# A change to a kernel

A Trainium2 kernel in raw Bass. Each change is traced through the code before it is run; then its result is given, and at the end why.

## The inputs

The reference program's inputs, by name, type and shape:

~~~text
x: float32 [4, 512, 512]
ctx_2048: float32 [4, 512, 512]
mask_BxS2_bk0: bool [4, 512]
L0_attn_in_proj_w: float32 [2320, 512]
L0_attn_out_proj_w: float32 [512, 1024]
L0_attn_D: float32 [16]
L0_attn_dt_bias: float32 [16]
L0_attn_A_log: float32 [16]
L0_attn_bnorm_w: float32 [128]
L0_attn_cnorm_w: float32 [128]
L0_attn_ln_w: float32 [512]
L0_attn_ln_b: float32 [512]
L0_ffn_W_r: float32 [512, 1]
L0_ffn_b_r: float32 [1]
L0_ffn_W1: float32 [512, 2048]
L0_ffn_b1: float32 [2048]
L0_ffn_W2: float32 [2048, 512]
L0_ffn_b2: float32 [512]
L0_ffn_position_ids: int32 [4, 1024]
L0_ffn_cache_position: int32 [1024]
L1_attn_weight_qkv: float32 [768, 512]
L1_attn_weight_proj: float32 [512, 512]
L1_ffn_w1: float32 [1408, 512]
L1_ffn_w2: float32 [512, 1408]
L1_ffn_w3: float32 [1408, 512]
~~~

## The kernel

This version passes the check below. Parts that the changes do not touch are left out, as marked.

~~~python
from contextlib import ExitStack
import numpy as np
import concourse.bass as bass
from concourse import mybir
# ... lines 5 to 16 stand in the diff
TPB = SEQ // P
KD = D // P
EPS = 1e-5
DI, DS, NH, HD = 1024, 128, 16, 64
DPROJ = 2 * DI + 2 * DS + NH
HG = 4
NG = NH // HG
SLOTS = 128
DFF = 2048
KF = DFF // P
WCHUNKS = 3
AH, AKV, AHD = 16, 4, 32
R = AH // AKV
AGS = (R + 2) * AHD
QKV = AKV * AGS
SCALE = float(D) ** -0.5
ASCALE = float(AHD) ** -0.5
HID = 1408
KH = HID // P
ABS, QUARTERS = 8, 4
MAGIC = 1.5 * 2.0 ** 23
FP8_MAX = 448.0
HANDED_ON = {"squared": ("bc_squared", NT), "d_mean": ("bc_turned", NT), "e_mean": ("bcT_ready", NT),
             "f_mean": ("pair_done", NT), "e_normal": ("cb_ready", NT), "f_centred": ("sums_done", NT),
             "f_scale": ("ex_ready", NT), "f_rounded": ("y_skip", NT), "h_scale": ("x_scaled", NT),
             "h_rounded": ("out_done", NT), "h_gain": ("bc_scaled", NT), "v_ready": ("y_done", 2 * NT),
             "q_step": ("y_gated", 2 * NT), "u_mean": ("y_turned", 2 * NT), "v_mean": ("y_added", 2 * NT)}
class Waits:
    def __init__(self, engine, sig):
        self.engine, self.sig, self.seen = engine, sig, {}
    def wait_ge(self, name, count):
        if self.seen.get(name, 0) < count:
            self.engine.wait_ge(self.sig(name), count + HANDED_ON.get(name, (name, 0))[1])
            self.seen[name] = count
class Steps:
    def __init__(self):
        self.n = 0
    def next(self):
        self.n += 1
# ... lines 56 to 60 left out
        self.of, self.let_go = {}, {}
# ... lines 62 to 66 left out
        self.of[key] = self.banks[at]
        long, after = self.held[key[0]]
# ... lines 69 to 73 left out
class Region:
    def __init__(self, nc, start, end):
        self.nc, self.at, self.end = nc, start, end
    def room(self, shape, dt):
        size = SIZE[dt]
# ... lines 79 to 81 left out
    def one(self, name, shape, dt=F32):
        at, self.at = self.at, self.at + self.room(shape, dt)
        assert self.at <= self.end, (name, self.at, self.end)
        return self.nc.alloc_sbuf_tensor_at(name, list(shape), dt, offset=at)
    def ring(self, name, count, shape, dt=F32):
        return [self.one(f"{name}_{n}", shape, dt) for n in range(count)]
def decoder_kernel(nc, x_in, ctx_in, ctxT_in, mask_in, win_in, wout_in, d_in, dtb_in, alog_in, bw_in, cw_in,
                   lnw_in, lnb_in, wr_in, br_in, w1_in, b1_in, w2_in, b2_in, wqkv_in, wproj_in,
                   f1_in, f2_in, f3_in, out):
    with ExitStack() as top:
        signals = {}
        def sig(name):
            name = HANDED_ON.get(name, (name, 0))[0]
            if name not in signals:
                signals[name] = top.enter_context(nc.semaphore(name))
            return signals[name]
# ... lines 98 to 131 left out
        land_at = [ph.at]
        da_hi, da_lo = (ph.ring(n, 4, [P, HG // 2, P], F32R) for n in ("da_hi", "da_lo"))
        land_at.append(ph.at)
        wgt = ph.ring("wgt", NG, [P, HG, P])
        land_at.append(ph.at)
        y = ph.ring("y", 2, [P, DI])
        land_at.append(ph.at)
        yT_hi, yT_lo = ph.one("yT_hi", [P, DI], F32R), ph.one("yT_lo", [P, DI], F32R)
        off = ph.one("off", [P, 512])
        state = ph.one("state", [P, DI])
        land = [Region(nc, at, top_end).one(f"land_{n}", [P, KD * 512]) for n, at in enumerate(land_at)]
        cuts = [(2 * DI, DPROJ), (DI, DI + 512), (DI + 512, 2 * DI), (0, 512), (512, DI)]
        todo = [(win_hi[:, :, a:b], win_lo[:, :, a:b], win_in[:, :, a:b], b - a) for a, b in cuts]
        todo += [(wout_hi[:, a:a + KD, :], wout_lo[:, a:a + KD, :], wout_in[:, a:a + KD, :], D)
                 for a in range(0, DI // P, KD)]
        NP = len(todo)
        lands = [0, 1, 2, 3, 1, 2, 3]
        rounds = [lands[:n].count(lands[n]) for n in range(NP)]
        groups = [(0, 0, 1), (0, 1, TPB)] + [(b, 0, TPB) for b in range(1, BATCH)]
        def group_of(i):
            return min(i, 1) if i < TPB else i // TPB + 1
        def piece_view(n):
            return land[lands[n]][:, 0:KD * todo[n][3]].rearrange("p (k n) -> p k n", k=KD)
        def heads(ap, a, b):
            return ap[:, a:b].unsqueeze(2).broadcast_to([P, b - a, HD])
        def by_head(ap):
            return ap.rearrange("p (h d) -> p h d", d=HD)
        def order_of(m):
            b, c = divmod(m, TPB)
            return 3 * b + c - 1, 3 * b + c
        rt = Region(nc, fixed.at, top_end)
        gathered_hi, gathered_lo = (rt.one(n, [P, KD, BATCH * SLOTS], F32R) for n in ("gathered_hi", "gathered_lo"))
        place_start = rt.at
        place = rt.ring("place", BATCH, [P, SEQ])
        route = rt.ring("route", BATCH, [P, 8, TPB])
        place_end = rt.at
        b1, b2 = rt.one("b1", [P, KF]), rt.one("b2", [P, D])
        spare_end = rt.at
        in_win = (win_end - rt.at) // (KD * SEQ * SIZE[F32])
# ... lines 171 to 179 stand in the diff
        wchunk = [chunk_place.ring(f"wchunk{m}", WCHUNKS, [P, D]) for m in range(2)]
        qtmp_start = chunks_start - 2 * SEQ * SIZE[F32]
        qtmp = Region(nc, qtmp_start, chunks_start).one("qtmp", [P, 2 * SEQ])
        ph = Region(nc, rt.at, qtmp_start)
        ctx = ph.ring("ctx", 2, [P, TPB, D])
        mk = ph.ring("mk", 2, [P, SEQ], U8)
        hide = ph.ring("hide", 2, [P, SEQ])
        wr, br = ph.one("wr", [P, D]), ph.one("br", [P, 1])
        before = ph.one("before", [P, P])
        count = ph.one("count", [P, SLOTS])
        tops = ph.one("tops", [P, BATCH])
        b_mv = ph.ring("b_mv", 2, [P, 8])
        c_mv = ph.ring("c_mv", 2, [P, 8])
        b_squares = ph.one("b_squares", [P, D], BF16)
        b_u, b_uT = ph.ring("b_u", 2, [P, D]), ph.ring("b_uT", 2, [P, D])
        sc = ph.ring("sc", 3, [P, SEQ])
        pT = ph.ring("pT", 2, [P, SEQ])
        sm = ph.ring("sm", 3, [P, 6])
        u3 = ph.ring("u3", 2, [P, TPB, D])
        wrow, spare = ph.one("wrow", [P, SEQ]), ph.one("spare", [P, SEQ])
        pick = ph.one("pick", [P, TPB, SLOTS])
        ph = Region(nc, rt.at, qtmp_start)
        blk_start = ph.at
        half_hi, half_lo = ([ph.ring(f"{n}{m}", 2, [P, D], F32R) for m in range(2)] for n in ("half_hi", "half_lo"))
        c_h = ph.ring("c_h", 2, [P, BATCH * SLOTS])
        hT_hi, hT_lo = (ph.ring(n, 2, [P, BATCH * SLOTS], F32R) for n in ("hT_hi", "hT_lo"))
        stage = ph.one("stage", [P, KD * HID])
        wqkv_start = ph.at
        wqkv = ph.one("wqkv", [P, KD, QKV])
        wqkv_end = ph.at
        absd = ph.one("absd", [P, KD * HID // ABS])
        stages = [first_stage, stage, stage]
        blk_place = Region(nc, blk_start, wqkv_start)
        blk = blk_place.ring("blk", BATCH, [P, D])
        blk_end = blk_place.at
        wqkv_hi = Region(nc, fixed.at, place_start).one("wqkv_hi", [P, KD, QKV], F32R)
        wqkv_lo = Region(nc, wqkv_start, wqkv_end).one("wqkv_lo", [P, KD, QKV], F32R)
        late = [Region(nc, place_start, place_end), Region(nc, blk_start, blk_end)]
        half_start = wqkv_start - KD * HID * SIZE[F32] // 2
        after_ternary = [Region(nc, half_start, wqkv_start)]
        work = [Region(nc, fixed.at + KD * QKV * SIZE[F32R], place_start), Region(nc, place_end, spare_end),
                Region(nc, wqkv_end, qtmp_start), Region(nc, blk_end, half_start), Region(nc, qtmp_start, top_end)]
        wproj = work[3].one("wproj", [P, KD, D])
        def spread(name, number, shape, dt=F32, parts=work):
            made = []
            for k in range(number):
                part = next(p for p in parts if p.end - p.at >= Region.room(p, shape, dt) or p is parts[-1])
                made.append(part.one(f"{name}_{k}", shape, dt))
# ... lines 228 to 244 left out
        g = spread("g", 1, [P, HID], parts=late)[0]
        hqT = spread("hqT", 1, [P, HID], BF16, parts=late)[0]
        f_h = spread("f_h", 1, [P, HID], parts=late)[0]
        fq = spread("fq", 2, [P, D], BF16, parts=late)
        fqT = spread("fqT", 1, [P, D], BF16, parts=after_ternary)[0]
        hq = spread("hq", 2, [P, HID], BF16)
        order = [s * TPB + j for j in range(TPB) for s in range(BATCH)]
        parts = [(0, 512), (512, 1024), (1024, HID)]
# ... lines 253 to 279 left out
        def tensor_program(e):
# ... lines 281 to 430 left out
            def turn_p(i):
                bank = banks.claim(w, ("p", i), "pT_ready", i + 1)
                w.wait_ge("exped", i + 1)
                turn(bank, sc[i % 3], TPB, ident).then_inc(sig("p_turned"), 1)
# ... lines 435 to 450 left out
            def spread_tops(n):
                b, c = divmod(n, TPB)
                if c:
                    return
                w.wait_ge("tops_made", b + 1)
                e.transpose(banks.of["limits", b][:, P:P + KD * KD], tops[0:KD * KD, b:b + 1].broadcast_to([KD * KD, P]),
                            ident[0:KD * KD, 0:KD * KD]).then_inc(sig("limits_turned"), 1)
            def spread_weights(n):
                b, c = divmod(n, TPB)
                if c < TPB - 1:
                    return
                bank = banks.claim(w, ("row", b), "route_kept", 3 * b + 1)
                w.wait_ge("weighed", b + 1)
                for c in range(TPB):
                    made = e.transpose(bank[:, c * P:(c + 1) * P], route[b][:, 2, c:c + 1].broadcast_to([P, P]),
                                       ident[:])
                made.then_inc(sig("route_turn"), 1)
            def positions(n):
                b, c = divmod(n, TPB)
                if c < TPB - 1:
                    return
                bank = banks.claim(w, ("pos", b), "route_step", 7 * b + 6)
                w.wait_ge("consts", 10)
                w.wait_ge("route_step", 7 * b + 5)
                e.matmul(bank[:, 0:TPB], before[:], route[b][:, 4, :], start=True, stop=False)
                e.matmul(bank[:, 0:TPB], ones[:], route[b][:, 5, :], start=False, stop=True).then_inc(
                    sig("route_turn"), 1)
            def gather(n):
                b, c = divmod(n, TPB)
                if c < TPB - 1:
                    return
                bank = banks.claim(w, ("rows", b), "gathered_lo", b + 1)
                w.wait_ge("picked", b + 1)
                for k in range(KD):
                    made = product(bank[:, k * P:(k + 1) * P],
                                   [(u3[b % 2][:, c, k * P:(k + 1) * P], pick[:, c, :]) for c in range(TPB)])
                made.then_inc(sig("route_turn"), 1)
            def turn_pick(n):
                b, c = divmod(n, TPB)
                if c < TPB - 1:
                    return
                bank = banks.claim(w, ("place", b), "route_kept", 3 * b + 3)
# ... lines 493 to 515 stand in the diff
            banks.use([n for n in range(8) if banks.banks[n] not in accs])
            def ffn_up(f):
                bank = banks.claim(w, ("up", f), "hT_hi", f + 1)
                w.wait_ge("gathered_lo", BATCH)
                w.wait_ge("half_lo_0", f + 1)
                hi, lo = half_hi[0][f % 2], half_lo[0][f % 2]
                pairs = []
                for k in range(KD):
                    cols = slice(k * P, (k + 1) * P)
                    pairs += thrice(hi[:, cols], lo[:, cols], gathered_hi[:, k, :], gathered_lo[:, k, :])
                product(bank[:], pairs).then_inc(sig("up_done"), 1)
            def ffn_down(f):
                w.wait_ge("hT_lo", f + 1)
                w.wait_ge("half_lo_1", f + 1)
                for b in range(BATCH):
                    slots = slice(b * SLOTS, (b + 1) * SLOTS)
                    made = product(accs[b][:], thrice(hT_hi[f % 2][:, slots], hT_lo[f % 2][:, slots],
                                                      half_hi[1][f % 2][:], half_lo[1][f % 2][:]),
                                   start=f == 0, stop=f == KF - 1)
                made.then_inc(sig("down_done"), 1)
            def ternary_total(n):
                bank = banks.claim(w, ("total", n), "total_kept", n + 1)
                w.wait_ge("abs_summed", ABS * (n + 1))
                e.matmul(bank[:, 0:ABS], ones[:], abs_sum[:], start=True, stop=True).then_inc(sig("totalled"), 1)
            ffn_up(0)
            for f in range(KF):
                if f in (0, 6, 13):
                    ternary_total((0, 6, 13).index(f))
                if f + 1 < KF:
                    ffn_up(f + 1)
                ffn_down(f)
            def scatter(n):
                i = order[n]
                b, c = divmod(i, TPB)
                bank = banks.claim(w, ("scatter", n), "x_routed", n + 1)
                w.wait_ge("blk_ready", b + 1)
                e.matmul(bank[:], place[b][:, c * P:(c + 1) * P], blk[b][:], start=True, stop=True).then_inc(
                    sig("scattered"), 1)
            def turn_du(n):
# ... lines 555 to 589 left out
            def f_up(n):
                for p, (a, b) in enumerate(parts):
                    bank = banks.claim(w, ("g", n, p), "g_ready", 3 * n + p + 1)
                    w.wait_ge("fq_turned", 16 * n + 16)
                    w.wait_ge("ternary", 3 * QUARTERS)
                    product(bank[:, 0:b - a], [(fqT[:, k * P:(k + 1) * P], f1[:, k, a:b]) for k in range(KD)]
                            ).then_inc(sig("g_done"), 1)
                    bank = banks.claim(w, ("h", n, p), "h_ready", 3 * n + p + 1)
                    product(bank[:, 0:b - a], [(fqT[:, k * P:(k + 1) * P], f3[:, k, a:b]) for k in range(KD)]
                            ).then_inc(sig("h_done"), 1)
            def f_down(n):
                bank = banks.claim(w, ("down", n), "x_done", n + 1)
                w.wait_ge("hq_turned", 16 * n + 16)
                product(bank[:], [(hqT[:, k * P:(k + 1) * P], f2[:, k, :]) for k in range(KH)]).then_inc(
                    sig("f_done"), 1)
            banks.use(range(8))
            for n in range(NT + 5):
                t0, t1, t2, t3, t4, t5 = (n - lag if 0 <= n - lag < NT else None for lag in range(6))
# ... lines 608 to 620 left out
                if t3 is not None:
                    turn_eu(t3)
                if t5 is not None:
                    f_down(t5)
                if t4 is not None:
                    f_up(t4)
        def vector_program(e):
# ... lines 628 to 641 left out
            def normal(i):
# ... lines 643 to 646 left out
                e.tensor_scalar(un[:], x[i][:], a_mv[b % 2][:, c, 0:1], a_rs[b % 2][:, 2, c:c + 1],
                                ALU.subtract, ALU.mult).then_inc(sig("u_ready"), 1)
# ... lines 649 to 656 left out
            def low_uT(i):
                w.wait_ge("uT_hi", i + 1)
                e.tensor_tensor(a_uT_lo[i % 2][:].rearrange("p k n -> p (k n)"), un[:],
                                a_uT_hi[i % 2][:].bitcast(F32).rearrange("p k n -> p (k n)"),
                                ALU.subtract).then_inc(sig("uT_lo"), 1)
            def low_piece(n):
                w.wait_ge("win_hi", n + 1)
                hi, lo, _, _ = todo[n]
                e.tensor_tensor(lo, piece_view(n), hi.bitcast(F32), ALU.subtract).then_inc(sig("win_lo"), 1)
# ... lines 666 to 728 left out
            def gate_y(m, n):
# ... lines 730 to 735 left out
                part = y[m % 2][:, cols]
                e.tensor_tensor(part, part, banks.of["y", m, n][:], ALU.add).then_inc(sig("y_added"), 1)
                w.wait_ge("z_ready", 2 * m + 2)
                w.wait_ge("y_added", 2 * m + n + 1)
                e.tensor_tensor(part, part, zs[m % 2][:, cols], ALU.mult).then_inc(sig("y_gated"), 1)
            def gate_z(i, n):
                part = zs[i % 2][:, n * 512:(n + 1) * 512]
                w.wait_ge("z_tanh", 2 * i + n + 1)
                e.scalar_tensor_tensor(out=part, in0=part, scalar=1.0, in1=banks.of["proj_z", i, 3 + n][:],
# ... lines 745 to 754 left out
            def add_state(m):
# ... lines 756 to 759 left out
                for n in range(2):
                    bank, part = banks.of["state", m, n], state[:, n * 512:(n + 1) * 512]
                    w.wait_ge("state_done", 2 * si + n + 1)
                    if c:
                        w.wait_ge("state_decayed", 2 * b + c)
                        e.tensor_tensor(part, part, bank[:], ALU.add).then_inc(sig("state_ready"), 1)
                    else:
                        if b:
                            w.wait_ge("off_done", 6 * b)
                        e.tensor_copy(part, bank[:]).then_inc(sig("state_ready"), 1)
            def low_yT(k, n):
                cols = slice(n * 512, (n + 1) * 512)
                w.wait_ge("yT_hi", 2 * k + n + 1)
                e.tensor_tensor(yT_lo[:, cols], banks.of["yT", k, n][:], yT_hi[:, cols].bitcast(F32),
                                ALU.subtract).then_inc(sig("yT_lo"), 1)
# ... lines 775 to 856 left out
            def to_fp8(val, tmp, done, n):
# ... lines 858 to 867 left out
                e.tensor_tensor(val, val, tmp, ALU.subtract).then_inc(sig(done), 1)
# ... lines 869 to 950 left out
            def low_gathered(n):
                b, c = divmod(n, TPB)
                if c < TPB - 1:
                    return
                slots = slice(b * SLOTS, (b + 1) * SLOTS)
                w.wait_ge("route_kept", 3 * b + 2)
                e.tensor_tensor(gathered_lo[:, :, slots], banks.of["rows", b][:].rearrange("p (k s) -> p k s", k=KD),
                                gathered_hi[:, :, slots].bitcast(F32), ALU.subtract).then_inc(sig("gathered_lo"), 1)
# ... lines 959 to 973 left out
            def memory_scales(n):
                b, c = divmod(n, TPB)
                if c:
                    return
                _, safe, inv, deq = (bscale[:, b, n, :] for n in range(4))
                w.wait_ge("limits_turned", 2 * b + 2)
                e.tensor_scalar(safe, banks.of["limits", b][:, P:P + KD * KD], 1e-6, None, ALU.max).then_inc(
                    sig("scale_step"), 1)
                w.wait_ge("scale_step", 3 * b + 1)
                e.tensor_scalar(deq, safe, 1.0 / FP8_MAX, None, ALU.mult)
                e.reciprocal(inv, safe).then_inc(sig("scale_step"), 1)
                w.wait_ge("scale_step", 3 * b + 2)
                e.tensor_scalar(inv, inv, FP8_MAX, None, ALU.mult).then_inc(sig("scale_step"), 1)
            def memory_magic(b, n):
                part = wq[:, b].rearrange("p k n -> p (k n)")[:, n * 2 * SEQ:(n + 1) * 2 * SEQ]
                w.wait_ge("q_step", 4 * (2 * b + n) + 1)
                e.tensor_scalar(qtmp[:].bitcast(U32), part.bitcast(U32), 0x7F800000, None, ALU.bitwise_and).then_inc(
                    sig("vector_step"), 1)
                w.wait_ge("vector_step", own.next())
                e.tensor_scalar(qtmp[:], qtmp[:], 2.0 ** -6, 1.5 * 2.0 ** 20, ALU.max, ALU.mult).then_inc(
                    sig("fp8_magic"), 1)
            def quantise(n, half):
                b, c = divmod(n, TPB)
                if c == TPB - 1 and b < BATCH - 1:
                    memory_magic(b, half)
            w.wait_ge("x_mixed", NT)
            def low_half(m, f):
                w.wait_ge(f"half_hi_{m}", f + 1)
                e.tensor_tensor(half_lo[m][f % 2][:], wchunk[m][f % WCHUNKS][:], half_hi[m][f % 2][:].bitcast(F32),
                                ALU.subtract).then_inc(sig(f"half_lo_{m}"), 1)
            def ternary_scale(n):
                w.wait_ge("totalled", n + 1)
                e.tensor_reduce(fs[:, 4 * n + 3:4 * n + 4], banks.of["total", n][:, 0:ABS], AX.X, ALU.add).then_inc(
                    sig("total_kept"), 1)
                w.wait_ge("total_kept", n + 1)
                e.tensor_scalar(fs[:, 4 * n + 1:4 * n + 2], fs[:, 4 * n + 3:4 * n + 4], 1.0 / (D * HID), EPS,
                                ALU.mult, ALU.max).then_inc(sig("vector_step"), 1)
                w.wait_ge("vector_step", own.next())
                e.reciprocal(fs[:, 4 * n + 2:4 * n + 3], fs[:, 4 * n + 1:4 * n + 2]).then_inc(sig("vector_step"), 1)
                w.wait_ge("vector_step", own.next())
            def ternary_part(n, q):
                cols = slice(q * KD * HID // QUARTERS, (q + 1) * KD * HID // QUARTERS)
                part = stages[n][:, cols]
                dst = (f1, f3, f2)[n][:].rearrange("p a b -> p (a b)")[:, cols]
                w.wait_ge("vector_step", own.n)
                e.tensor_scalar(part, part, fs[:, 4 * n + 2:4 * n + 3], 1.0, ALU.mult, ALU.min).then_inc(
                    sig("vector_step"), 1)
                w.wait_ge("vector_step", own.next())
                e.tensor_scalar(part, part, -1.0, MAGIC, ALU.max, ALU.add).then_inc(sig("vector_step"), 1)
# ... lines 1023 to 1039 stand in the diff
                    weigh(t4)
# ... lines 1041 to 1061 stand in the diff
                                ALU.subtract).then_inc(sig("hT_lo"), 1)
            def low_qkv(n):
                cols = slice(n * KD // 2, (n + 1) * KD // 2)
                w.wait_ge("wqkv_hi", n + 1)
                e.tensor_tensor(wqkv_lo[:, cols, :], wqkv[:, cols, :], wqkv_hi[:, cols, :].bitcast(F32),
                                ALU.subtract).then_inc(sig("wqkv_lo"), 1)
            for f in range(KF):
                low_h(f)
                if f + 1 < KF:
                    low_half(1, f + 1)
                if f + 2 < KF:
                    low_half(0, f + 2)
                if f in (4, 6):
                    memory_magic(BATCH - 1, f // 2 - 2)
                if f in (0, 7, 14):
                    ternary_scale((0, 7, 14).index(f))
                for n, first in enumerate((0, 7, 14)):
                    if first <= f < first + QUARTERS:
                        ternary_part(n, f - first)
            w.wait_ge("small_loaded", 144)
            w.wait_ge("down_done", KF)
            for b in range(BATCH):
                e.tensor_tensor(blk[b][:], banks.of["acc", b][:], b2[:], ALU.add).then_inc(sig("blk_ready"), 1)
            low_qkv(0)
            low_qkv(1)
            def add_routed(n):
                i = order[n]
                b, c = divmod(i, TPB)
                w.wait_ge("x_kept", i + 1)
                w.wait_ge("scattered", n + 1)
                e.scalar_tensor_tensor(out=x[i][:], in0=banks.of["scatter", n][:], scalar=route[b][:, 2, c:c + 1],
                                       in1=x[i][:], op0=ALU.mult, op1=ALU.add,
                                       accum_out=d_sum[:, n:n + 1]).then_inc(sig("x_routed"), 1)
            def low_du(n):
                w.wait_ge("uT_hi", 2 * NT + n + 1)
                e.tensor_tensor(d_uT_lo[:], banks.of["du", n][:], d_uT_hi[:].bitcast(F32), ALU.subtract).then_inc(
                    sig("uT_lo"), 1)
            def attend_scores(n):
                s = n % BATCH
# ... lines 1101 to 1104 left out
            def attend_softmax(n):
# ... lines 1106 to 1119 left out
                e.tensor_tensor(by_key(low), by_key(raw), top_.unsqueeze(1).broadcast_to([P, s + 1, AH]),
                                ALU.subtract).then_inc(sig("at_step"), 1)
# ... lines 1122 to 1183 left out
            def f_quantise(n):
# ... lines 1185 to 1189 left out
                e.tensor_scalar(fq[n % 2][:], fu[:], MAGIC, 127.0, ALU.subtract, ALU.min).then_inc(
# ... lines 1191 to 1206 left out
            def h_quantise(n):
# ... lines 1208 to 1210 left out
                e.tensor_scalar(hq[n % 2][:], f_h[:], MAGIC, 127.0, ALU.subtract, ALU.min).then_inc(
# ... lines 1212 to 1220 left out
            for n in range(NT + 5):
                t0, t1, t2, t3, t4, t5 = (n - lag if 0 <= n - lag < NT else None for lag in range(6))
                if t5 is not None:
                    f_gate(t5, 2)
# ... lines 1225 to 1228 left out
                if t5 is not None:
                    h_scale(t5)
                if t4 is not None:
                    add_to_x(t4, "e", "crossed", d_mv[2][t4 % 2], "f", "x_crossed")
                if t5 is not None:
                    h_quantise(t5)
                if t3 is not None:
                    e_fp8(t3)
# ... lines 1237 to 1253 left out
                if t5 is not None:
                    add_down(t5)
# ... lines 1256 to 1263 left out
        def scalar_program(e):
# ... lines 1265 to 1400 left out
            def square_v(i):
                square_rows(i, "v", c_mv[i % 2])
# ... lines 1403 to 1421 left out
            def exp_scores(i):
                s = sm[i % 3]
                w.wait_ge("bias_ready", i + 1)
                e.activation(sc[i % 3][:], sc[i % 3][:], ACT.Exp, bias=s[:, 1:2], scale=SCALE,
                             accum_out=s[:, 3:4]).then_inc(sig("exped"), 1)
            def keep_pT(i):
                w.wait_ge("p_turned", i + 1)
                if i >= 2:
                    w.wait_ge("recalled", i - 1)
                e.activation(pT[i % 2][:], banks.of["p", i][:], ACT.Copy).then_inc(sig("pT_ready"), 1)
# ... lines 1432 to 1436 left out
                if b:
                    w.wait_ge("route_step", 7 * (b - 1) + 1)
                e.activation(wrow[:], banks.of["row", b][:], ACT.Copy).then_inc(sig("route_kept"), 1)
            def high_gathered(n):
                b, c = divmod(n, TPB)
                if c < TPB - 1:
                    return
                w.wait_ge("route_turn", 4 * b + 3)
                e.activation(gathered_hi[:, :, b * SLOTS:(b + 1) * SLOTS],
                             banks.of["rows", b][:].rearrange("p (k s) -> p k s", k=KD), ACT.Copy).then_inc(
                    sig("route_kept"), 1)
            def keep_place(n):
                b, c = divmod(n, TPB)
                if c < TPB - 1:
                    return
                w.wait_ge("route_turn", 4 * b + 4)
                e.activation(place[b][:], banks.of["place", b][:], ACT.Copy).then_inc(sig("route_kept"), 1)
            def high_half(m, f):
                w.wait_ge(f"wchunk_loaded_{f % WCHUNKS}", 32 * (f // WCHUNKS + 1))
                if f >= 2:
                    w.wait_ge(("up_done", "down_done")[m], f - 1)
                else:
                    w.wait_ge("recalled", NT)
                e.activation(half_hi[m][f % 2][:], wchunk[m][f % WCHUNKS][:], ACT.Copy).then_inc(
                    sig(f"half_hi_{m}"), 1)
            def sum_abs(n, part):
                cols = slice(part * KD * HID // ABS, (part + 1) * KD * HID // ABS)
                w.wait_ge(f"stage_loaded_{part // (ABS // 2)}", 16 * (n + 1))
                if n:
                    w.wait_ge("totalled", n)
                    w.wait_ge("abs_summed", ABS * n + part)
                elif part:
                    w.wait_ge("abs_summed", part)
                e.activation((absd if n else first_absd)[:], stages[n][:, cols], ACT.Abs,
                             accum_out=abs_sum[:, part:part + 1]).then_inc(sig("abs_summed"), 1)
            def sum_first(n):
                if n >= NT - ABS:
                    sum_abs(0, n + ABS - NT)
# ... lines 1475 to 1507 stand in the diff
                if f >= 2:
                    w.wait_ge("hT_lo", f - 1)
                    w.wait_ge("down_done", f - 1)
                for dst in (c_h[f % 2], hT_hi[f % 2]):
                    made = e.activation(dst[:], banks.of["up", f][:], ACT.Gelu_apprx_tanh, bias=b1[:, f:f + 1])
                made.then_inc(sig("hT_hi"), 1)
            def keep_x(i):
                b, c = divmod(i, TPB)
                w.wait_ge("kept_ready", 4 * b + 4)
                e.activation(x[i][:], x[i][:], ACT.Identity, bias=route[b][:, 0, c:c + 1],
                             scale=route[b][:, 1, c:c + 1]).then_inc(sig("x_kept"), 1)
            w.wait_ge("gathered_lo", BATCH)
            w.wait_ge("route_kept", 3 * BATCH)
            for f in range(KF):
                gelu(f)
                if f + 1 < KF:
                    high_half(1, f + 1)
                if f + 2 < KF:
                    high_half(0, f + 2)
                keep_x(f)
                for n, first in ((1, 2), (2, 10)):
                    for part in range(3 * (f - first), min(3 * (f - first) + 3, ABS)):
                        if part >= 0:
                            sum_abs(n, part)
            w.wait_ge("w_loaded", 16)
            w.wait_ge("up_done", KF)
            for n in range(2):
                cols = slice(n * KD // 2, (n + 1) * KD // 2)
                e.activation(wqkv_hi[:, cols, :], wqkv[:, cols, :], ACT.Copy).then_inc(sig("wqkv_hi"), 1)
            def high_du(n):
                w.wait_ge("u_turned", 2 * NT + n + 1)
                if n:
                    w.wait_ge("qkv_done", 2 * n)
                e.activation(d_uT_hi[:], banks.of["du", n][:], ACT.Copy).then_inc(sig("uT_hi"), 1)
            def keep_qkv(n, h):
                if n >= 5:
                    w.wait_ge("pv_ready", PVS[TPB * ((n - 5) // TPB) + TPB])
                    w.wait_ge("prod_even", TPB * ((n - 5) // TPB) + TPB)
# ... lines 1546 to 1591 left out
            def e_normal(n):
                w.wait_ge("e_rstd", 3 * n + 3)
                w.wait_ge("ternary", 3 * QUARTERS)
# ... lines 1595 to 1597 left out
            def f_round(n):
                w.wait_ge("f_scale", n + 1)
                e.activation(fu[:], fu[:], ACT.Copy, bias=MAGIC, scale=fm[n % 3][:, 3:4]).then_inc(
                    sig("f_rounded"), 1)
            def h_round(n):
                w.wait_ge("h_scale", n + 1)
                e.activation(f_h[:], f_h[:], ACT.Copy, bias=MAGIC, scale=fm[n % 3][:, 9:10]).then_inc(
                    sig("h_rounded"), 1)
            w.wait_ge("blk_ready", BATCH)
            w.wait_ge("ternary", 3 * QUARTERS - 2)
            w.wait_ge("q_step", 8 * BATCH)
            for n in range(NT + 5):
                t0, t1, t2, t3, t4, t5 = (n - lag if 0 <= n - lag < NT else None for lag in range(6))
                if t5 is not None:
                    silu(t5, 2)
# ... lines 1613 to 1616 left out
                if t5 is not None:
                    h_round(t5)
# ... lines 1619 to 1634 left out
                if t3 is not None:
                    keep_eT(t3)
# ... lines 1637 to 1642 left out
        def gpsimd_program(e):
# ... lines 1644 to 1681 left out
            def decay_logs(i):
# ... lines 1683 to 1689 left out
                e.tensor_tensor(da, da, lg, ALU.subtract).then_inc(sig("dt_step"), 1)
# ... lines 1691 to 1696 left out
                e.tensor_tensor(low, da, dth[i % 2][:].bitcast(F32), ALU.subtract).then_inc(sig("dt_step"), 1)
# ... lines 1698 to 1805 left out
                b, c = divmod(n, TPB)
                if c:
                    return
                w.wait_ge(f"mask_loaded_{b % 2}", 16 * (b // 2 + 1))
                if b >= 2:
                    w.wait_ge("masked", TPB * (b - 1))
                e.tensor_scalar(hide[b % 2][:], mk[b % 2][:], -1.0, 1e30, ALU.add, ALU.mult).then_inc(
                    sig("hidden"), 1)
            def by_block(b, n, scale):
                part = wq[:, b].rearrange("p k n -> p (k n)")[:, n * 2 * SEQ:(n + 1) * 2 * SEQ]
                return part.rearrange("p (g n) -> p g n", n=P), bscale[:, b, scale, n * 2 * KD:(n + 1) * 2 * KD] \
                    .unsqueeze(2).broadcast_to([P, 2 * KD, P])
            def scale_up(b, n):
                view, scale = by_block(b, n, 2)
                w.wait_ge("scale_step", 3 * b + 3)
                w.wait_ge("scored", TPB * b + TPB)
                e.tensor_tensor(view, view, scale, ALU.mult).then_inc(sig("q_step"), 1)
            def half_memory(b, n):
                return wq[:, b].rearrange("p k n -> p (k n)")[:, n * 2 * SEQ:(n + 1) * 2 * SEQ]
            def round_add(b, n):
                w.wait_ge("fp8_magic", 2 * b + n + 1)
                e.tensor_tensor(half_memory(b, n), half_memory(b, n), qtmp[:], ALU.add).then_inc(sig("q_step"), 1)
            def round_off(b, n):
                w.wait_ge("q_step", 4 * (2 * b + n) + 2)
                e.tensor_tensor(half_memory(b, n), half_memory(b, n), qtmp[:], ALU.subtract).then_inc(
                    sig("q_step"), 1)
            def scale_down(b, n):
                view, scale = by_block(b, n, 3)
                w.wait_ge("q_step", 4 * (2 * b + n) + 3)
                e.tensor_tensor(view, view, scale, ALU.mult).then_inc(sig("q_step"), 1)
            def quantise(step, n, half):
                b, c = divmod(n, TPB)
                if c == TPB - 1 and b < BATCH - 1:
                    step(b, half)
            w.wait_ge("x_mixed", NT)
            diagonal(before[:], 1.0, ALU.is_gt, 1, -1, 0.0, "consts", 8)
            e.iota(count[:], [[1, SLOTS]], base=0, channel_multiplier=0,
                   allow_small_or_imprecise_dtypes=True).then_inc(sig("consts"), 1)
            for n in range(NT + 7):
# ... lines 1845 to 1867 stand in the diff
                    quantise(round_off, t6, 1)
                    quantise(scale_down, t6, 1)
                if t7 is not None:
                    keep_factors(t7)
            for half in range(2):
                for step in (scale_up, round_add, round_off, scale_down):
                    step(BATCH - 1, half)
            def attend_odd(n):
                s = n % BATCH
                w.wait_ge("qkv_ready", 2 * n + 2)
                if n:
                    w.wait_ge("at_step", 6 * (n - 1) + 1)
                for t in range(1, s + 1, 2):
                    e.tensor_tensor(grouped(prod[:, t, :]), q_of(n), shared(n - s + t, R * AHD), ALU.mult).then_inc(
                        sig("prod_odd"), 1)
            def weights(n, t):
                return at[:, 0, t * AH:(t + 1) * AH].rearrange("p (g r) -> p g r", g=AKV).unsqueeze(3) \
                    .broadcast_to([P, AKV, R, AHD])
            def attend_begin(n):
                w.wait_ge("at_step", 6 * n + 6)
                if n >= 2:
                    w.wait_ge("o_turned", n - 1)
                e.tensor_tensor(grouped(o[n % 2][:]), shared(n - n % BATCH, (R + 1) * AHD), weights(n, 0),
                                ALU.mult).then_inc(sig("o_begun"), 1)
            def attend_part(n, t):
                if t > n % BATCH:
                    return
                turn = PVS[n] + t - 1
                w.wait_ge("at_step", 6 * n + 6)
                if turn >= 2:
                    w.wait_ge(*pv_added[turn - 2])
                e.tensor_tensor(grouped(pv[turn % 2][:]), shared(n - n % BATCH + t, (R + 1) * AHD), weights(n, t),
                                ALU.mult).then_inc(sig("pv_ready"), 1)
            def attend_last(n):
                if n % BATCH < BATCH - 1:
                    return
                w.wait_ge("pv_ready", PVS[n] + 3)
                w.wait_ge("o_added", ADDS[n] + 2)
# ... lines 1906 to 1946 left out
            w.wait_ge("ternary", 3 * QUARTERS - 2)
            for n in range(NT + 5):
                t0, t1, t2, t3, t4, t5 = (n - lag if 0 <= n - lag < NT else None for lag in range(6))
# ... lines 1950 to 1952 left out
                if t5 is not None:
                    h_gain(t5)
# ... lines 1955 to 1959 left out
                if t3 is not None:
                    scale_eu(t3, 2, "e_fp8", t3 + 1, "eu_ready")
# ... lines 1962 to 1977 left out
        def sync_program(e):
# ... lines 1979 to 2006 left out
            def load_stage(n, half):
                cols = slice(half * KD * HID // 2, (half + 1) * KD * HID // 2)
                if n == 1:
                    w.wait_ge("route_kept", 3 * BATCH)
                if n == 2:
                    w.wait_ge("ternary", QUARTERS + (half + 1) * QUARTERS // 2)
# ... lines 2013 to 2016 left out
            for dst, src in ((lnw, lnw_in), (lnb, lnb_in)):
                e.dma_start(dst[:], src).then_inc(sig("ln_loaded"), 16)
# ... lines 2019 to 2022 left out
            for dst, src in ((dtb, dtb_in), (nega, alog_in), (dvec, d_in)):
                e.dma_start(dst[:], src.broadcast_to([P, NH])).then_inc(sig("small_loaded"), 16)
            for dst, src in ((bw, bw_in), (cw, cw_in)):
                e.dma_start(dst[:], src).then_inc(sig("small_loaded"), 16)
# ... lines 2027 to 2054 left out
            w.wait_ge("ternary", 3 * QUARTERS - 2)
# ... lines 2056 to 2083 left out
def kernel(**inputs):
# ... lines 2085 to 2093 left out
    laid = {
# ... lines 2095 to 2115 left out
        "f1": turned(g["L1_ffn_w1"], KD).reshape(P, KD * HID),
        "f2": turned(g["L1_ffn_w2"], KH).reshape(P, KH * D),
        "f3": turned(g["L1_ffn_w3"], KD).reshape(P, KD * HID),
# ... lines 2119 to 2129 left out
~~~

## The check

Each version is built for the chip and then run in the instruction-level simulator with its race detector on. The run must end, and the outputs must be finite and agree with the reference within bounds. A version can fail by a data race, a semaphore race, a deadlock, NaN or inf, wrong values, a read of memory that it has not written, or a refusal by the build. The simulator fills memory that was never written with NaN and refuses most reads of bytes that still belong to an earlier tile. The race detector takes semaphore waits and drains, with what follows from them, as order. Queue order serves between TensorE's matmuls and transposes, except in the row-tile case below; on another engine it does not order a compute instruction's write after an earlier compute instruction's read, whatever the distance. It also counts as data races, when nothing orders them, two engines on one PSUM bank and 32-partition quadrant, reads included; two matmuls from different row tiles of one tiling mode into one bank and quadrant; and two Pool instructions in which different Q7 cores both read or both write the same 16 partitions, the cores being counted from each operand's start partition. A wait on an engine's compute instruction covers its earlier compute instructions. Most reads of SBUF or PSUM bytes last written under another tensor's name are refused, padding included.

## Change 1, to the kernel above

~~~diff
--- before.py
+++ after.py
@@ -5,12 +5,13 @@
 F32 = mybir.dt.float32
 F32R = mybir.dt.float32r
 BF16 = mybir.dt.bfloat16
+F8 = mybir.dt.float8e4
 U32 = mybir.dt.uint32
 U8 = mybir.dt.uint8
 ALU = mybir.AluOpType
 ACT = mybir.ActivationFunctionType
 AX = mybir.AxisListType
-SIZE = {F32: 4, F32R: 4, BF16: 2, U8: 1}
+SIZE = {F32: 4, F32R: 4, BF16: 2, U8: 1, F8: 1}
 P = 128
 BATCH, SEQ, D = 4, 512, 512
 NT = BATCH * SEQ // P
@@ -171,9 +172,11 @@
         wq = rt.one("wq", [P, BATCH, KD, SEQ])
         bscale = rt.one("bscale", [P, BATCH, 4, KD * KD])
         first_absd = Region(nc, rt.at, top_end).one("first_absd", [P, KD * HID // ABS])
-        f1 = rt.one("f1", [P, KD, HID], BF16)
+        f1 = rt.one("f1", [P, KD, HID], F8)
+        pad1 = rt.one("pad1", [P, KD, HID], F8)
         first_stage = Region(nc, rt.at, top_end).one("first_stage", [P, KD * HID])
-        f3, f2 = rt.one("f3", [P, KD, HID], BF16), rt.one("f2", [P, KH, D], BF16)
+        f3, f2 = rt.one("f3", [P, KD, HID], F8), rt.one("f2", [P, KH, D], F8)
+        pad2 = rt.one("pad2", [P, 2 * KD, HID], F8)
         fs, abs_sum = rt.one("fs", [P, 12]), rt.one("abs_sum", [P, 8])
         chunks_start = top_end - 2 * WCHUNKS * D * SIZE[F32]
         chunk_place = Region(nc, chunks_start, top_end)
@@ -493,23 +496,23 @@
                 turn(bank, pick[:].rearrange("p c s -> p (c s)"), TPB, ident).then_inc(sig("route_turn"), 1)
             for n in range(NT + 7):
                 t0, t1, t2, t3, t4, t5, t6, t7 = (n - lag if 0 <= n - lag < NT else None for lag in range(8))
+                if t3 is not None:
+                    turn_p(t3)
                 if t2 is not None:
                     scores(t2)
                     turn_limits(t2)
-                if t3 is not None:
-                    spread_tops(t3)
+                if t6 is not None:
+                    gather(t6)
                 if t1 is not None:
                     turn_u(t1)
                 if t3 is not None:
                     recall(t3)
-                if t4 is not None:
-                    spread_weights(t4)
+                if t2 is not None:
+                    spread_tops(t2)
                 if t7 is not None:
                     turn_pick(t7)
-                if t6 is not None:
-                    gather(t6)
-                if t2 is not None:
-                    turn_p(t2)
+                if t4 is not None:
+                    spread_weights(t4)
                 if t5 is not None:
                     positions(t5)
             accs = [banks.claim(w, ("acc", b), "blk_ready", b + 1) for b in range(BATCH)]
@@ -1023,17 +1026,17 @@
                 w.wait_ge("vector_step", own.next())
                 if n:
                     w.wait_ge("ternary", QUARTERS)
-                e.tensor_scalar(dst, part, MAGIC, None, ALU.subtract).then_inc(sig("ternary"), 1)
+                e.tensor_scalar(dst, part, MAGIC, None, ALU.subtract, saturate=False).then_inc(sig("ternary"), 1)
             for n in range(NT + 7):
                 t0, t1, t2, t3, t4, t5, t6, t7 = (n - lag if 0 <= n - lag < NT else None for lag in range(8))
-                if t7 is not None:
-                    low_gathered(t7)
                 if t5 is not None:
                     select(t5)
                 if t4 is not None:
                     quantise(t4, 0)
                 if t6 is not None:
                     quantise(t6, 1)
+                if n == NT + 4:
+                    low_half(0, 0)
                 if t2 is not None:
                     mask_scores(t2)
                 if t4 is not None:
@@ -1041,21 +1044,21 @@
                     weights_done(t4)
                 if t2 is not None:
                     memory_tops(t2)
+                if t3 is not None:
+                    memory_scales(t3)
                 if t1 is not None:
                     memory_limits(t1)
                 if t3 is not None:
-                    memory_scales(t3)
-                if t3 is not None:
                     add_recalled(t3)
-                if n == NT + 4:
-                    low_half(0, 0)
-                    low_half(1, 0)
                 if t2 is not None:
                     invert_sum(t2)
                 if t5 is not None:
                     pick_slots(t5)
+                if t6 is not None:
+                    low_gathered(t6)
                 if n == NT + 4:
                     low_half(0, 1)
+                    low_half(1, 0)
             def low_h(f):
                 w.wait_ge("hT_hi", f + 1)
                 e.tensor_tensor(hT_lo[f % 2][:], c_h[f % 2][:], hT_hi[f % 2][:].bitcast(F32),
@@ -1475,33 +1478,34 @@
             w.wait_ge("x_mixed", NT)
             for n in range(NT + 7):
                 t0, t1, t2, t3, t4, t5, t6, t7 = (n - lag if 0 <= n - lag < NT else None for lag in range(8))
-                if t3 is not None:
-                    keep_pT(t3)
-                if t4 is not None:
-                    square_v(t4)
                 if t0 is not None:
                     square_u(t0)
                 if t4 is not None:
+                    square_v(t4)
+                if t2 is not None:
+                    exp_scores(t2)
+                if t4 is not None:
                     normal_v(t4)
+                if n == NT + 4:
+                    high_half(0, 0)
                 if t6 is not None:
                     sum_first(t6)
-                if t2 is not None:
-                    exp_scores(t2)
                 if t1 is not None:
                     keep_uT(t1)
-                if n == NT + 4:
-                    high_half(0, 0)
-                    high_half(1, 0)
                 if t0 is not None:
                     normal_u(t0)
+                if n == NT + 4:
+                    high_half(0, 1)
                 if t4 is not None:
                     keep_row(t4)
                 if t6 is not None:
                     high_gathered(t6)
                 if t7 is not None:
                     keep_place(t7)
+                if t2 is not None:
+                    keep_pT(t2)
                 if n == NT + 4:
-                    high_half(0, 1)
+                    high_half(1, 0)
             def gelu(f):
                 w.wait_ge("small_loaded", 144)
                 w.wait_ge("up_done", f + 1)
@@ -1845,23 +1849,23 @@
                 t0, t1, t2, t3, t4, t5, t6, t7 = (n - lag if 0 <= n - lag < NT else None for lag in range(8))
                 if t4 is not None:
                     mean_v(t4)
+                if t6 is not None:
+                    quantise(scale_up, t6, 1)
                 if t0 is not None:
                     mean_u(t0)
                 if t1 is not None:
                     hide_masked(t1)
                 if t4 is not None:
                     quantise(round_add, t4, 0)
-                if t4 is not None:
                     deviation_v(t4)
-                    quantise(round_off, t4, 0)
                 if t3 is not None:
                     quantise(scale_up, t3, 0)
+                if t4 is not None:
+                    quantise(round_off, t4, 0)
                 if t0 is not None:
                     deviation_u(t0)
                 if t6 is not None:
                     quantise(round_add, t6, 1)
-                if t5 is not None:
-                    quantise(scale_up, t5, 1)
                 if t4 is not None:
                     quantise(scale_down, t4, 0)
                 if t6 is not None:
~~~

### Trace

1. Hunks in order.
- Header: adds `F8` and `SIZE[F8] = 1`.
- Layout: `f1`, `f3`, `f2` become `F8`; `pad1` and `pad2` are added.
- Tensor loop: `turn_p` goes from the end at t2 to the start at t3, `spread_tops` from t3 to t2; `gather` and `spread_weights` are reordered. PSUM banks and `route_turn`, `limits_turned` are touched.
- `ternary_part`: adds `saturate=False`.
- Vector loop: `low_gathered` goes from t7 to t6, `memory_scales` before `memory_limits`; `low_half` calls are spread out.
- Scalar loop: `keep_pT` goes from t3 at the start to t2 at the end; `square_u` before `square_v`; `exp_scores` is earlier; `high_half` calls are reordered.
- Pool loop: `scale_up(.., 1)` goes from t5 to t6; `round_off` moves after `deviation_v`.

2. Do addresses shift? One fp8 weight takes 4·1408 = 5632 bytes, and `f2` takes 11·512 = 5632. `f1` + `pad1` = 11264, the old size of `f1`, so `first_stage` stays. `f3` + `f2` + `pad2` = 5632 + 5632 + 11264 = 22528, the old sum. `fs` and all that follows keep their addresses. There is no growth.

3. Who writes the bytes that the fp8 reads see? `first_absd` takes 704·4 = 2816 bytes at the start of `f1`, now over quarters 0 and 1 (1408 bytes each). `ternary_scale(0)` waits `totalled` 1, which follows `abs_summed` 8, so its writers are done. `f3` and `f2` overlay `first_stage`; the parts with n ≥ 1 wait `ternary` 4, after the last read of that stage. Four quarters of 1408 columns fill each weight under its own name. The pads are never read. Closed.

4. Are the values and operands legal? After the clamp and `- MAGIC` the values are -1, 0 or 1, exact in fp8, so saturation has nothing to change. The destination is SBUF. The matmuls pair bf16 `fqT` or `hqT` as stationary with fp8 moving. The Trainium skill says fp8 without DoubleRow runs at bf16 speed; it does not state whether a bf16 operand may be paired with an fp8 one. No printed line forbids it. This stays a small build risk, as does the keyword `saturate`.

5. Can `keep_pT(t2)` deadlock, since Scalar waits for `p_turned` i+1 and the transpose is in Tensor's next trip? For i = 0: Scalar trip 2 ends waiting on `turn_p(0)`, first in Tensor trip 3, which needs `exped` 1 from earlier in Scalar trip 2. Tensor must first finish trip 2: `scores(0)`, `turn_limits(0)`, `turn_u(1)`, `spread_tops(0)`; none needs anything after `keep_pT` in Scalar trip 2. For i = 5: `recalled` 4 comes from `recall(3)` in trip 6, one before Scalar trip 7. The last, i = 15: Scalar trip 17 and Tensor trip 18, both inside `NT + 7` = 23 trips. Moving both calls across the loop edge is nearly a rotation. `recall(t3)` finds the copy from the previous Scalar trip. Closed.

6. Does `spread_tops(t2)` close a cycle? It waits `tops_made` b+1 from Vector's `memory_tops(t2)` in the same trip. Before that, Vector wants `scores(t2)` and `turn_limits(t2)`, both earlier on Tensor. `weigh(t4)` may need `normal_v(t4)`; Scalar runs that after `exp_scores(t2)`, which can only need `mask_scores(t2)`, before `weigh`. `memory_scales(t3)` then waits `limits_turned` 2b+2, issued one trip before. The transpose writes columns from P of the limits bank after `tops_made`, so the preceding read is ordered.

7. `route_turn` counts: for b, `spread_weights` is in trip 4b+7, `positions` 4b+8, `gather` 4b+9, `turn_pick` 4b+10, the next `spread_weights` 4b+11. Counts 4b+1 to 4b+4 still mean the same work. `route_kept` gets 3b+1, 3b+2, 3b+3 in trips 4b+7, 4b+9, 4b+10. For b = 0 these are trips 7, 9 and 10; for b = 3, 19, 21 and 22.

8. Is `low_gathered(t6)` too early? It waits `route_kept` 3b+2 from `high_gathered(t6)` in the same trip. That waits `gather(t6)`, fed by `picked` b+1 from Vector's preceding trip. Scalar calls `high_gathered` before `keep_pT`. The rows bank is released by `gathered_lo` b+1 at the end of Vector's trip, earlier than before. The choice of bank in `claim` is left out; each release named in the printed claims comes without needing the later claimant.

9. Pool and `q_step`: for b = 0, `scale_up` half 0 is in trip 6 (count 1), `round_add`, `round_off`, `scale_down` in trip 7 (2 to 4), then half 1's four steps in trip 9 (5 to 8). For b = 1 half 0 starts in trip 10 (9). Vector's `memory_magic(0, 1)` waits 5, which now comes in the same trip, after only `mean_v(t4)` on Pool. Pool's `round_add` then waits `fp8_magic` 2. The direction is one way, so no cycle. That wait for 5 also covers the `qtmp` read of `round_off` at 3. For b = 2 half 1 is in trip 17; b = 3 follows the loop. The Trainium skill says consecutive Pool instructions are not a barrier between Q7 cores; the steps keep their `q_step` waits or a Vector round trip. With t4 at c = 3, t3 is at c = 0, so the moved `round_off` meets no `scale_up`.

10. Halves at trip 20: `half_hi` and `half_lo` cover 8 tiles of 2048 bytes = 16384, the bytes of the two `ctx` tiles. Each first Scalar write waits `recalled` 16, and Vector's `low_half` waits on that Scalar write. `half_hi_0` gets 1 then 2 and `half_hi_1` gets 1, whatever the interleaving. The loads behind `wchunk_loaded` are left out. Vector's early `low_half(0, 0)` needs only Scalar's `high_half(0, 0)`, which comes before `sum_first` and `high_gathered`. Closed as far as printed.

11. `square_u` before `square_v`: both may use one scratch, `b_squares`, and `square_rows` is left out. Their statistics are in separate rings `b_mv` and `c_mv`. Pool calls `mean_v` then `mean_u`, both ahead of `deviation_v`, so the exchange makes no visible cycle. `pT` reuse keeps its `recalled` wait. The `sc` ring is read by `turn_p` in the same place relative to the next trip's scores; its reuse wait is left out.

12. Weighing: no certain fault shows. The riskiest new access is Tensor's `spread_tops(t2)` write into the limits bank in the trip that reads it; `w.wait_ge("tops_made", b + 1)` closes it. The rotated `turn_p` and `keep_pT` are closed by `exped` and `p_turned`. What remains is the mixed-dtype matmul and the hidden bank choice. The forecast is a pass.

Verdict before the run: it passes the check (chance of passing: 82 in 100).

### Result

The version passed the check.

## Why change 1 passed

A near version failed with a data race:

~~~text
RaceCondition: Single-core race (core 0)
WRITE(first_stage_148) without proper synchronization with prior op WRITE(ctx_0_160) that updates ctx_loaded_0 to 16, but this WRITE only waited on ctx_loaded_0 >= 0. Both are SDMA packets (numbered per (queue, engine) ring, over the whole run, in the order their producers registered them): prior is packets on HWDGE queue of SP (qSPDynamicHW) engines 0,1,2,3,4,5,6,7,8,9,10,11,12,13,14,15 (#32 on engine 0); current is packets on HWDGE queue of SP (qSPDynamicHW) engines 0,1,2,3,4,5,6,7,8,9,10,11,12,13,14,15 (#47 on engine 0): same ring (engine 0), but no packet from #32 up to (not including) #47 [cut]
[cut]
~~~

From that version to this one:

~~~diff
--- before.py
+++ after.py
@@ -174,6 +174,8 @@
         first_absd = Region(nc, rt.at, top_end).one("first_absd", [P, KD * HID // ABS])
         f1 = rt.one("f1", [P, KD, HID], F8)
+        pad1 = rt.one("pad1", [P, KD, HID], F8)
         first_stage = Region(nc, rt.at, top_end).one("first_stage", [P, KD * HID])
         f3, f2 = rt.one("f3", [P, KD, HID], F8), rt.one("f2", [P, KH, D], F8)
+        pad2 = rt.one("pad2", [P, 2 * KD, HID], F8)
         fs, abs_sum = rt.one("fs", [P, 12]), rt.one("abs_sum", [P, 8])
         chunks_start = top_end - 2 * WCHUNKS * D * SIZE[F32]
~~~

The riskiest place is the SBUF layout. `first_stage` overlays whatever `rt` allocates next, and `ph`, with `ctx` first, begins at `rt.at` after `abs_sum`. The code sets the rule: the tensors after `first_stage` must fill its 4·1408·4 = 22528 bytes before `fs` begins.

Here `f3`, `f2` and `pad2` take 5632 + 5632 + 11264 = 22528, so `fs`, `abs_sum` and `ctx_0` lie beyond the stage. `pad1` restores the old 11264 bytes before it.

Take the start of `f1` as 0, with no rounding by `room`, whose body is left out. In the near version `first_stage` runs from 5632 to 28160, while `fs` starts at 16896 and `ctx_0` at 16976. The overlap with the `ctx` ring is 11184 bytes: all 8192 of `ctx_0` and 2992 of `ctx_1`. The message names that pair: the load into `first_stage` follows the load into `ctx_0` and waited only for `ctx_loaded_0 >= 0`. It shared an SP ring with the earlier load, and the Trainium skill's DMA page says that within one queue of one SDMA engine, when a later descriptor completes, an earlier one is guaranteed to have finished reading but not writing, so the queue does not order this write after the earlier write. The pads remove the shared bytes, so no wait is needed.

In the reordered loops, `tops_made`, `exped`, `p_turned`, `route_kept` and `q_step` still carry the hand-overs of the moved `spread_tops`, `turn_p`, `keep_pT`, `low_gathered` and `scale_up`.

On a chip. No chip run of this version is shown, and a pass in the simulator leaves that open.

The trace in hindsight. The forecast was right. Step 2 decided it: `f1` + `pad1` = 11264 and `f3` + `f2` + `pad2` = 22528 recount correctly, so "`fs` and all that follows keep their addresses". It did not add that `ctx` would otherwise lie under `first_stage`. One line of step 1 is false: it says that on Pool `round_off` moves after `deviation_v`, but `round_off` already stood after it; the diff moves it past `quantise(scale_up, t3, 0)`, as step 9 treats it. The forecast does not rest on that line.

The pass settles step 4's doubt for this build and simulator: bf16 stationary with fp8 moving, and `saturate=False`, were accepted with values within bounds. Steps 8, 10 and 11 rested partly on left-out lines: the bank choice in `claim`, the chunk loads and `square_rows`. Step 6 guessed at the inputs of `weigh` and `exp_scores`. The run reported no fault in any of them.

To carry over. When a tensor in a hand-placed layout shrinks, add up every overlay that starts at the same allocation cursor. Check that the tensors under it still cover its full size before the next live buffer begins.
